# A change to a kernel

A Trainium2 kernel in Tile for eight cores. Each change is traced through the code before it is run; then its result is given, and at the end why.

## The inputs

From the reference program:

~~~python
kernel_name = 'mk_metaformer_d1_conv_nhwc256_r2_977fab'
~~~

The reference program's inputs, by name, type and shape, before any split over the cores:

~~~text
x: bfloat16 [4, 32, 32, 128]
L0_conv_w_offset: bfloat16 [3, 3, 128, 27]
L0_conv_b_offset: bfloat16 [27]
L0_conv_filt: bfloat16 [128, 128, 3, 3]
L0_ffn_gate_w: bfloat16 [128, 8]
L0_ffn_gate_b: bfloat16 [8]
L0_ffn_W1: bfloat16 [8, 128, 256]
L0_ffn_b1: bfloat16 [8, 256]
L0_ffn_W2: bfloat16 [8, 256, 128]
L0_ffn_b2: bfloat16 [8, 128]
~~~

## The kernel

This version passes the check below.

~~~python
import numpy as np
import concourse.bass as bass
from concourse import mybir
F32 = mybir.dt.float32
BF16 = mybir.dt.bfloat16
F16 = mybir.dt.float16
ALU = mybir.AluOpType
ACT = mybir.ActivationFunctionType
CORES = 8
TILES = 4
CHUNKS = 6
E = 8
def input_shard_spec():
    return {"x": (("core_a", "core_b"), None, None, None)}
def kernel(tc, ins, outs):
    nc = tc.nc
    out = outs[0]
    x = ins["x"].rearrange("b h w c -> (b h w) c")
    p = np.arange(128)
    a, w = p // 32, p % 32
    base = np.zeros((128, 27), np.float32)
    base[:, 0:9] = (a + 2)[:, None]
    base[:, 9:18] = w[:, None] + (np.arange(9) % 3)[None, :] - 1
    tie = np.tile(-1e-6 * np.arange(8, dtype=np.float32), (128, 1))
    const_np = np.concatenate(
        [
            np.eye(128, dtype=np.float32),
            base,
            np.tile(np.arange(32, dtype=np.float32), (128, 1)),
            tie,
            a[:, None],
            a[:, None] + 4,
            np.ones((128, 1)),
        ],
        axis=1,
    ).astype(np.float32)
    const_dram = nc.inline_tensor(np.ascontiguousarray(const_np), name="const_tab")
    flags_np = np.full((2, CHUNKS + 1), 1e-6, np.float32)
    flags_np[1, CHUNKS] = 16
    flags_np[0, CHUNKS] = 0
    flags_np[0, 0] = 3e38
    flags_np[1, CHUNKS - 1] = 3e38
    flags_dram = nc.inline_tensor(flags_np, name="flag_tab")
    zeros_dram = nc.inline_tensor(np.zeros((1, 1024), np.float32), name="zero_tab")
    with (
        tc.sbuf_pool(name="cst", bufs=1) as cst,
        tc.sbuf_pool(name="wk", bufs=2) as wk,
        tc.sbuf_pool(name="big", bufs=1) as big,
        tc.psum_pool(name="pA", bufs=1) as pA,
        tc.psum_pool(name="pB", bufs=4) as pB,
        tc.psum_pool(name="pO", bufs=1) as pO,
        tc.psum_pool(name="pC", bufs=2) as pC,
    ):
        nc.scalar.preload_act_table(ACT.Gelu)
        pid = nc.sync.partition_id()
        half = pid % 2
        xl = big.tile([128, CHUNKS, 128], BF16, name="xl")
        flags = cst.tile([128, CHUNKS + 1], F32, name="flags")
        cf = cst.tile([128, 198], F32, name="cf")
        woff = cst.tile([128, 9, 27], BF16, name="woff")
        boff = cst.tile([128, 27], BF16, name="boff")
        filt = cst.tile([128, 1152], BF16, name="filt")
        gw = cst.tile([128, 8], BF16, name="gw")
        gbb = cst.tile([128, 8], BF16, name="gbb")
        gwb = cst.tile([128, 8], BF16, name="gwb")
        w1b = cst.tile([128, 8, 256], BF16, name="w1b")
        b2p = cst.tile([128, 128], BF16, name="b2p")
        w1 = cst.tile([128, 8, 256], BF16, name="w1")
        w2 = cst.tile([128, 8, 2, 128], BF16, name="w2")
        warm = cst.tile([128, 512], BF16, name="warm")
        nc.vector.memset(warm[:], 0.5)
        for i in range(16):
            pw = pB.tile([128, 512], F32, name="pw", tag="B")
            nc.tensor.matmul(pw[:], lhsT=warm[:, 0:128], rhs=warm[:], start=True, stop=True)
        nc.scalar.dma_start(out=cf[:], in_=const_dram[:, :])
        nc.sync.dma_start(
            out=xl[:, 1:5, :], in_=x[bass.ds(half * 512, 512), :].rearrange("(j p) c -> p j c", p=128)
        )
        nc.sync.dma_start(
            out=xl[:, 0:6:5, :],
            in_=x[bass.ds(half * 384, 640), :].rearrange("(g p) c -> p g c", p=128)[:, 0:5:4, :],
        )
        nc.sync.dma_start(out=flags[:], in_=flags_dram[bass.ds(half, 1), :].broadcast_to([128, CHUNKS + 1]))
        nc.scalar.dma_start(out=woff[:], in_=ins["L0_conv_w_offset"].rearrange("i j c o -> c (i j) o"))
        nc.scalar.dma_start(
            out=boff[:], in_=ins["L0_conv_b_offset"].rearrange("(a o) -> a o", a=1).broadcast_to([128, 27])
        )
        nc.sync.dma_start(out=filt[:], in_=ins["L0_conv_filt"].rearrange("f c i j -> f (c i j)"))
        nc.sync.dma_start(out=w1[1:128], in_=ins["L0_ffn_W1"][:, 1:128, :].rearrange("e d h -> d e h"))
        nc.sync.dma_start(
            out=w1b[1:128],
            in_=ins["L0_ffn_W1"][:, 0:1, :].rearrange("e a h -> a e h").broadcast_to([127, 8, 256]),
        )
        nc.sync.dma_start(out=w1[0:1], in_=ins["L0_ffn_b1"].rearrange("(a e) h -> a e h", a=1))
        nc.sync.dma_start(
            out=w1b[0:1].rearrange("a e h -> a (e h)"), in_=zeros_dram[:, :].bitcast(BF16)
        )
        nc.sync.dma_start(out=gw[:], in_=ins["L0_ffn_gate_w"][:, :])
        nc.sync.dma_start(out=gwb[:], in_=ins["L0_ffn_gate_w"][0:1, :].broadcast_to([128, 8]))
        nc.sync.dma_start(
            out=gbb[:], in_=ins["L0_ffn_gate_b"].rearrange("(a o) -> a o", a=1).broadcast_to([128, 8])
        )
        nc.gpsimd.memset(b2p[:], 0.0)
        nc.sync.dma_start(out=b2p[0:8, :], in_=ins["L0_ffn_b2"][:, :])
        nc.sync.dma_start(out=w2[:], in_=ins["L0_ffn_W2"].rearrange("e (k h) d -> h e k d", k=2))
        ident = cst.tile([128, 128], F16, name="ident")
        identb = cst.tile([128, 128], BF16, name="identb")
        basec = cst.tile([128, 27], F32, name="basec")
        mhalf = cst.tile([128, 8], F32, name="mhalf")
        iota = cf[:, 155:187]
        lo_y, hi_y, ones = cf[:, 195:196], cf[:, 196:197], cf[:, 197:198]
        xT = [big.tile([128, CHUNKS, 4, 32], F16, name=f"xT{i}") for i in range(3)]
        xTr = [v[:].rearrange("c j r w -> c (j r) w") for v in xT]
        Z = [[big.tile([128, 3, 128], F16, name=f"Z{ki}_{j}") for j in range(5)] for ki in range(3)]
        filtT = cst.tile([128, 9, 128], F16, name="filtT")
        offA = big.tile([128, TILES, 27], F32, name="offA")
        off = [offA[:, t] for t in range(TILES)]
        mkA = big.tile([128, TILES, 9], F32, name="mkA")
        okA = big.tile([128, TILES, 9], F32, name="okA")
        tres = [big.tile([128, 2, 128], F32, name=f"tres{q}") for q in range(2)]
        res = big.tile([128, TILES, 128], F32, name="res")
        xn2T = [big.tile([128, 2, 128], F16, name=f"xn2T{q}") for q in range(2)]
        xn2s = [big.tile([128, 128], F16, name=f"xn2_{t}") for t in range(TILES)]
        cwp = [big.tile([128, 2, 128], F16, name=f"cwp{q}") for q in range(2)]
        cws = [big.tile([128, 2, 8], F32, name=f"cw{q}") for q in range(2)]
        w1c = cst.tile([128, 8, 256], F16, name="w1c")
        gwc = cst.tile([128, 8], F16, name="gwc")
        gbt = cst.tile([128, 8], F32, name="gbt")
        nc.gpsimd.memset(mhalf[:], -0.5)
        nc.gpsimd.memset(xTr[0][:, :, 0:1], 0.0)
        nc.gpsimd.memset(xTr[2][:, :, 31:32], 0.0)
        nc.gpsimd.tensor_copy(identb[:], cf[:, 0:128])
        GROUPS = [slice(1, 3), slice(3, 5), slice(0, 6, 5)]
        mv = [big.tile([128, 2, 2], F32, name=f"mv{g}") for g in range(3)]
        rs = [big.tile([128, 2], F32, name=f"rs{g}") for g in range(3)]
        nm = [big.tile([128, 2], F32, name=f"nm{g}") for g in range(3)]
        xn = [big.tile([128, 2, 128], F16, name=f"xn{g}") for g in range(3)]
        pxs, sts = [None] * 3, [None] * 3
        def ln_stats(g):
            xg = xl[:, GROUPS[g], :]
            st = wk.tile([128, 2, 6], F32, name="st")
            for i in range(2):
                nc.vector.bn_stats(st[:, i, :], xg[:, i, :])
            sts[g] = st
        def ln_rstd(g):
            for i in range(2):
                nc.vector.bn_aggr(mv[g][:, i, :], sts[g][:, i, :])
            if g < 2:
                nc.vector.tensor_scalar_add(rs[g][:], mv[g][:, :, 1], 1e-6)
            else:
                nc.vector.tensor_tensor(rs[g][:], mv[g][:, :, 1], flags[:, 0:6:5], ALU.add)
            nc.gpsimd.tensor_tensor(rs[g][:], rs[g][:], mhalf[:, 0:2], ALU.pow)
        def ln_norm(g, eng):
            xg = xl[:, GROUPS[g], :]
            nc.vector.scalar_tensor_tensor(nm[g][:], mv[g][:, :, 0], -1.0, rs[g][:], ALU.mult, ALU.mult)
            px = pB.tile([128, 2, 4, 32], F16, name="px", tag="B")
            for i in range(2):
                sc, bi = rs[g][:, i : i + 1], nm[g][:, i : i + 1]
                if eng is nc.scalar and i == 1:
                    nc.scalar.activation(xn[g][:, i, :], xg[:, i, :], ACT.Identity, bias=bi, scale=sc)
                else:
                    nc.vector.tensor_scalar(xn[g][:, i, :], xg[:, i, :], sc, bi, ALU.mult, ALU.add)
            for i in range(2):
                nc.tensor.transpose(px[:, i].rearrange("c r w -> c (r w)"), xn[g][:, i, :], ident[:])
            pxs[g] = px
        def ln_copy(g, copy):
            px, sl = pxs[g], GROUPS[g]
            copy(xT[0][:, sl, :, 1:32], px[:, :, :, 0:31])
            copy(xT[1][:, sl], px[:])
            copy(xT[2][:, sl, :, 0:31], px[:, :, :, 1:32])
        def filt_transposes():
            fv = filt[:].rearrange("f (c k) -> f k c", k=9)
            for g in range(3):
                pt = pB.tile([128, 3, 128], BF16, name="pt", tag="B")
                for k in range(3):
                    nc.tensor.transpose(pt[:, k, :], fv[:, 3 * g + k, :], identb[:])
                nc.scalar.copy(filtT[:, 3 * g : 3 * g + 3, :], pt[:])
        def make_off(t):
            po = pO.tile([128, 27], F32, name="po", tag="O")
            for k in range(9):
                ki, kj = divmod(k, 3)
                r = 4 * t + 3 + ki
                nc.tensor.matmul(
                    po[:],
                    lhsT=xTr[kj][:, r : r + 4, :].rearrange("c r w -> c (r w)"),
                    rhs=woff[:, k, :],
                    start=(k == 0),
                    stop=(k == 8),
                )
            nc.vector.tensor_add(off[t], po[:], basec[:])
            nc.scalar.activation(mkA[:, t], off[t][:, 18:27], ACT.Tanh, scale=0.5)
        def near_mask(t):
            nc.vector.tensor_scalar(okA[:, t], off[t][:, 0:9], lo_y, None, ALU.is_ge)
            nc.vector.scalar_tensor_tensor(okA[:, t], off[t][:, 0:9], hi_y, okA[:, t], ALU.is_le, ALU.mult)
        def make_z(j, ki):
            pz = pB.tile([128, 3, 128], F32, name="pz", tag="B")
            r = 4 * j + 1 + ki
            nc.tensor.matmul(
                pz[:],
                lhsT=xTr[1][:, r : r + 4, :].rearrange("c r w -> c (r w)"),
                rhs=filtT[:, 3 * ki : 3 * ki + 3, :],
                start=True,
                stop=True,
            )
            nc.scalar.copy(Z[ki][j][:], pz[:])
        SEQ = [1, 0, 2, 3]
        SLOT = {t: i % 2 for i, t in enumerate(SEQ)}
        dds = [big.tile([128, 9, 40], F32, name=f"dd{i}") for i in range(2)]
        mks = [big.tile([128, 9], F32, name=f"mk{i}") for i in range(2)]
        hhs = [big.tile([128, 9, 40], F16, name=f"hh{i}") for i in range(2)]
        hys = [big.tile([128, 9, 8, 2], F16, name=f"hy{i}") for i in range(2)]
        def hat_dist(t, eng, ks=slice(0, 9)):
            dd, n = dds[SLOT[t]][:, ks], ks.stop - ks.start
            eng.tensor_tensor(
                dd[:, :, 0:32],
                off[t][:, 9:18][:, ks].unsqueeze(2).to_broadcast([128, n, 32]),
                iota.unsqueeze(1).to_broadcast([128, n, 32]),
                ALU.subtract,
            )
            eng.tensor_tensor(
                dd[:, :, 32:40],
                off[t][:, 0:9][:, ks].unsqueeze(2).to_broadcast([128, n, 8]),
                iota[:, 0:8].unsqueeze(1).to_broadcast([128, n, 8]),
                ALU.subtract,
            )
            nc.scalar.activation(dd, dd, ACT.Abs)
        def hat_mask(t):
            nc.gpsimd.tensor_scalar(mkA[:, t], mkA[:, t], 0.5, 0.5, ALU.mult, ALU.add)
            nc.gpsimd.tensor_tensor(mks[SLOT[t]][:], mkA[:, t], okA[:, t], ALU.mult)
        def hat_weights(t, ks=slice(0, 9)):
            hh, hy, n = hhs[SLOT[t]][:, ks], hys[SLOT[t]][:, ks], ks.stop - ks.start
            nc.vector.tensor_scalar(hh, dds[SLOT[t]][:, ks], 1.0, -1.0, ALU.min, ALU.add)
            nc.vector.tensor_tensor(
                hy,
                hh[:, :, 32:40].unsqueeze(3).to_broadcast([128, n, 8, 2]),
                mks[SLOT[t]][:, ks].unsqueeze(2).unsqueeze(3).to_broadcast([128, n, 8, 2]),
                ALU.mult,
            )
        STEPS = [(t, ki) for t in SEQ for ki in range(3)]
        STs, pss, Ss, pcs = {}, {}, {}, {}
        def products(t, ki):
            hh, hy = hhs[SLOT[t]], hys[SLOT[t]]
            ST = wk.tile([128, 3, 8, 16, 2], F16, name="ST", bufs=4)
            for kj in (2, 0, 1):
                k = 3 * ki + kj
                eng = nc.gpsimd if kj == 2 and ki < 2 and (t, ki) != STEPS[0] else nc.vector
                eng.tensor_tensor(
                    ST[:, kj],
                    hy[:, k].unsqueeze(2).to_broadcast([128, 8, 16, 2]),
                    hh[:, k, 0:32].rearrange("p (a b) -> p a b", b=2).unsqueeze(1).to_broadcast([128, 8, 16, 2]),
                    ALU.mult,
                )
            STs[t, ki] = ST
        def transposes(t, ki):
            ps = pB.tile([128, 3, 2, 128], F16, name="ps", tag="B")
            for kj in range(3):
                for ch in range(2):
                    nc.tensor.transpose(
                        ps[:, kj, ch, :],
                        STs[t, ki][:, kj, 4 * ch : 4 * ch + 4].rearrange("p a b c -> p (a b c)"),
                        ident[:],
                    )
            s = wk.tile([128, 3, 2, 128], F16, name="S", bufs=4)
            if ki < 2:
                nc.scalar.copy(s[:], ps[:])
            else:
                nc.vector.tensor_copy(s[:], ps[:])
            Ss[t, ki] = s
        def gather(t, ki):
            if ki == 0:
                pcs[t] = pO.tile([128, 128], F32, name="pc", tag="O")
            for kj in range(3):
                for ch in range(2):
                    nc.tensor.matmul(
                        pcs[t][:],
                        lhsT=Ss[t, ki][:, kj, ch, :],
                        rhs=Z[ki][t + ch][:, kj, :],
                        start=(ki == 0 and kj == 0 and ch == 0),
                        stop=(ki == 2 and kj == 2 and ch == 1),
                    )
        ln2 = {}
        def residual(t):
            q, i = divmod(t, 2)
            nc.vector.tensor_add(tres[q][:, i, :], pcs[t][:], res[:, t, :])
        def ln2_stats(t):
            q, i = divmod(t, 2)
            tr = tres[q][:, i, :]
            st2 = wk.tile([128, 6], F32, name="st2")
            mv2 = wk.tile([128, 2], F32, name="mv2")
            nc.vector.bn_stats(st2[:], tr)
            nc.vector.bn_aggr(mv2[:], st2[:])
            rs2 = wk.tile([128, 1], F32, name="rs2")
            nc.vector.tensor_scalar_add(rs2[:], mv2[:, 1:2], 1e-5)
            nc.gpsimd.tensor_tensor(rs2[:], rs2[:], mhalf[:, 0:1], ALU.pow)
            ln2[t] = (mv2, rs2)
        def ln2_norm(t):
            q, i = divmod(t, 2)
            mv2, rs2 = ln2[t]
            nm2 = wk.tile([128, 1], F32, name="nm2")
            nc.vector.scalar_tensor_tensor(nm2[:], mv2[:, 0:1], -1.0, rs2[:], ALU.mult, ALU.mult)
            nc.vector.tensor_scalar(
                xn2s[t][:, 1:128], tres[q][:, i, 1:128], rs2[:], nm2[:], ALU.mult, ALU.add
            )
        def ln2_transpose(t):
            q, i = divmod(t, 2)
            pt2 = pA.tile([128, 128], F16, name="pt2", tag="A")
            nc.tensor.transpose(pt2[:], xn2s[t][:], ident[:])
            nc.scalar.copy(xn2T[q][:, i, :], pt2[:])
        lgs = [big.tile([128, 2, 8], F32, name=f"lg{q}") for q in range(2)]
        m8s = [big.tile([128, 2, 8], F32, name=f"m8{q}") for q in range(2)]
        ths = [big.tile([128, 2, 8], F32, name=f"th{q}") for q in range(2)]
        def gate_a(q):
            pg = pA.tile([128, 2, 8], F32, name="pg", tag="A")
            for i in range(2):
                nc.tensor.matmul(pg[:, i, :], lhsT=xn2T[q][:, i, :], rhs=gwc[:], start=True, stop=True)
            lg, m8, th = lgs[q], m8s[q], ths[q]
            nc.vector.tensor_tensor(lg[:], pg[:], gbt[:].unsqueeze(1).to_broadcast([128, 2, 8]), ALU.add)
            for i in range(2):
                nc.vector.max(m8[:, i, :], lg[:, i, :])
            z = wk.tile([128, 2, 8], F32, name="z")
            nc.vector.tensor_tensor(z[:], lg[:], m8[:, :, 0:1].to_broadcast([128, 2, 8]), ALU.subtract)
            nc.scalar.activation(th[:], z[:], ACT.Tanh, scale=0.5)
        def gate_b(q):
            lg, m8, th = lgs[q], m8s[q], ths[q]
            den = wk.tile([128, 2, 8], F32, name="den")
            nc.vector.tensor_scalar(den[:], th[:], -1.0, 1.0, ALU.mult, ALU.add)
            nc.vector.reciprocal(den[:], den[:])
            ex = wk.tile([128, 2, 8], F32, name="ex")
            nc.vector.scalar_tensor_tensor(ex[:], th[:], 1.0, den[:], ALU.add, ALU.mult)
            sm = wk.tile([128, 2], F32, name="sm")
            nc.vector.reduce_sum(sm[:], ex[:], axis=mybir.AxisListType.X)
            nc.vector.reciprocal(sm[:], sm[:])
            sel = wk.tile([128, 2, 8], F32, name="sel")
            for i in range(2):
                nc.vector.tensor_scalar(
                    sel[:, i, :], lg[:, i, :], m8[:, i, 1:2], sm[:, i : i + 1], ALU.is_ge, ALU.mult
                )
            nc.vector.tensor_mul(cws[q][:], sel[:], ex[:])
            nc.gpsimd.tensor_copy(cwp[q][:, :, 0:8], cws[q][:])
        paccs, cwTs = {}, {}
        def expert_bias(q):
            pct = pA.tile([128, 2, 128], F16, name="pct", tag="A")
            for i in range(2):
                nc.tensor.transpose(pct[:, i, :], cwp[q][:, i, :], ident[:])
            cwTs[q] = wk.tile([128, 2, 128], F16, name="cwT")
            nc.vector.tensor_copy(cwTs[q][:], pct[:])
        hs, mines = {}, {}
        def ffn_up(t, g):
            ph = pB.tile([128, 2, 2, 128], F32, name="ph", tag="B")
            for j in range(2):
                for kc in range(2):
                    nc.tensor.matmul(
                        ph[:, j, kc, :],
                        lhsT=w1c[:, 2 * g + j, 128 * kc : 128 * kc + 128],
                        rhs=xn2T[t // 2][:, t % 2, :],
                        start=True,
                        stop=True,
                    )
            h = wk.tile([128, 2, 2, 128], BF16, name="h", bufs=6)
            nc.scalar.activation(h[:], ph[:], ACT.Gelu)
            hs[t, g] = h
        def ffn_down(t, gs):
            q, i = divmod(t, 2)
            n = 2 * len(gs)
            py = pB.tile([128, n, 128], F32, name="py", tag="B")
            for j in range(n):
                h = hs[t, gs[j // 2]]
                for kc in range(2):
                    nc.tensor.matmul(
                        py[:, j, :],
                        lhsT=h[:, j % 2, kc, :],
                        rhs=w2[:, 2 * gs[0] + j, kc, :],
                        start=(kc == 0),
                        stop=(kc == 1),
                    )
            return py
        def ffn_sum(t, gs, last):
            q, i = divmod(t, 2)
            n = 2 * len(gs)
            py = ffn_down(t, gs)
            ys = wk.tile([128, n, 128], F16, name="ys")
            nc.vector.tensor_tensor(
                ys[:], py[:], cws[q][:, i, 2 * gs[0] : 2 * gs[0] + n].unsqueeze(2).to_broadcast([128, n, 128]), ALU.mult
            )
            for j in range(n):
                nc.tensor.matmul(
                    paccs[t][:], lhsT=ident[:], rhs=ys[:, j, :], start=False, stop=(last and j == n - 1)
                )
        def ffn(t):
            q, i = divmod(t, 2)
            mine = big.tile([128, 128], BF16, name=f"mine{t}")
            mines[t] = mine
            ffn_up(t, 0)
            ffn_up(t, 1)
            if t == SEQ[0]:
                expert_bias(0)
            if t == SEQ[2]:
                expert_bias(1)
            paccs[t] = pC.tile([128, 128], F32, name="pacc", tag="C")
            nc.tensor.matmul(paccs[t][:], lhsT=cwTs[q][:, i, :], rhs=b2p[:], start=True, stop=False)
            ffn_sum(t, [0, 1], False)
            ffn_up(t, 2)
            ffn_up(t, 3)
            if t != SEQ[-1]:
                ffn_sum(t, [2, 3], True)
                nc.vector.tensor_add(mine[:], paccs[t][:], tres[q][:, i, :])
            else:
                ffn_sum(t, [2], True)
                acc = wk.tile([128, 128], F32, name="acc")
                nc.vector.tensor_add(acc[:], paccs[t][:], tres[q][:, i, :])
                py = ffn_down(t, [3])
                for j in range(2):
                    nc.vector.scalar_tensor_tensor(
                        (mine if j else acc)[:], py[:, j, :], cws[q][:, i, 6 + j : 7 + j], acc[:], ALU.mult, ALU.add
                    )
        ov = out.rearrange("b h w c -> (b h w) c").rearrange("(r t p) c -> p t r c", r=8, t=TILES, p=128)
        def far_samples():
            bad = big.tile([128, TILES, 9], F32, name="bad")
            nc.vector.tensor_mul(bad[:], mkA[:], okA[:])
            nc.vector.tensor_sub(bad[:], mkA[:], bad[:])
            ya = big.tile([128, TILES, 9], F32, name="ya")
            for t in range(TILES):
                for ki in range(3):
                    nc.vector.tensor_scalar(
                        ya[:, t, 3 * ki : 3 * ki + 3],
                        off[t][:, 3 * ki : 3 * ki + 3],
                        flags[:, CHUNKS : CHUNKS + 1],
                        float(ki - 3 + 4 * t),
                        ALU.add,
                        ALU.add,
                    )
            hxa = big.tile([128, TILES, 9, 32], F16, name="hxa")
            for t in range(TILES):
                dx = wk.tile([128, 9, 32], F32, name="dx")
                nc.vector.tensor_tensor(
                    dx[:],
                    off[t][:, 9:18].unsqueeze(2).to_broadcast([128, 9, 32]),
                    iota.unsqueeze(1).to_broadcast([128, 9, 32]),
                    ALU.subtract,
                )
                nc.scalar.activation(dx[:], dx[:], ACT.Abs)
                nc.vector.tensor_scalar(hxa[:, t], dx[:], 1.0, -1.0, ALU.min, ALU.add)
            with tc.For_i(0, 8) as c:
                xc = wk.tile([128, 128], BF16, name="xc")
                nc.sync.dma_start(out=xc[:], in_=x[bass.ds(c * 128, 128), :])
                stc = wk.tile([128, 6], F32, name="stc")
                mvc = wk.tile([128, 2], F32, name="mvc")
                nc.vector.bn_stats(stc[:], xc[:])
                nc.vector.bn_aggr(mvc[:], stc[:])
                rsc = wk.tile([128, 1], F32, name="rsc")
                nc.vector.tensor_scalar_add(rsc[:], mvc[:, 1:2], 1e-6)
                nc.gpsimd.tensor_tensor(rsc[:], rsc[:], mhalf[:, 0:1], ALU.pow)
                nmc = wk.tile([128, 1], F32, name="nmc")
                nc.vector.scalar_tensor_tensor(nmc[:], mvc[:, 0:1], -1.0, rsc[:], ALU.mult, ALU.mult)
                xnc = wk.tile([128, 128], F16, name="xnc")
                nc.vector.tensor_scalar(xnc[:], xc[:], rsc[:], nmc[:], ALU.mult, ALU.add)
                pxc = pA.tile([128, 128], F16, name="pxc", tag="A")
                nc.tensor.transpose(pxc[:], xnc[:], ident[:])
                xcT = wk.tile([128, 128], F16, name="xcT")
                nc.vector.tensor_copy(xcT[:], pxc[:])
                zc = wk.tile([128, 9, 128], F16, name="zc")
                for ki in range(3):
                    pz = pB.tile([128, 3, 128], F32, name="pzc", tag="B")
                    nc.tensor.matmul(
                        pz[:], lhsT=xcT[:], rhs=filtT[:, 3 * ki : 3 * ki + 3, :], start=True, stop=True
                    )
                    nc.scalar.copy(zc[:, 3 * ki : 3 * ki + 3, :], pz[:])
                for t in range(TILES):
                    dy = wk.tile([128, 9, 4], F32, name="dy")
                    nc.vector.tensor_tensor(
                        dy[:],
                        ya[:, t].unsqueeze(2).to_broadcast([128, 9, 4]),
                        iota[:, 0:4].unsqueeze(1).to_broadcast([128, 9, 4]),
                        ALU.subtract,
                    )
                    nc.scalar.activation(dy[:], dy[:], ACT.Abs)
                    nc.vector.tensor_scalar(dy[:], dy[:], 1.0, -1.0, ALU.min, ALU.add)
                    hyc = wk.tile([128, 9, 4], F16, name="hyc")
                    nc.vector.tensor_tensor(
                        hyc[:], dy[:], bad[:, t].unsqueeze(2).to_broadcast([128, 9, 4]), ALU.mult
                    )
                    pf = pC.tile([128, 128], F32, name="pf", tag="C")
                    for ki in range(3):
                        SF = wk.tile([128, 3, 4, 32], F16, name="SF")
                        for kj in range(3):
                            k = 3 * ki + kj
                            nc.vector.tensor_tensor(
                                SF[:, kj],
                                hyc[:, k].unsqueeze(2).to_broadcast([128, 4, 32]),
                                hxa[:, t, k].unsqueeze(1).to_broadcast([128, 4, 32]),
                                ALU.mult,
                            )
                        psf = pB.tile([128, 3, 128], F16, name="psf", tag="B")
                        for kj in range(3):
                            nc.tensor.transpose(
                                psf[:, kj, :], SF[:, kj].rearrange("p a b -> p (a b)"), ident[:]
                            )
                        sf = wk.tile([128, 3, 128], F16, name="sf")
                        nc.scalar.copy(sf[:], psf[:])
                        for kj in range(3):
                            k = 3 * ki + kj
                            nc.tensor.matmul(
                                pf[:], lhsT=sf[:, kj, :], rhs=zc[:, k, :], start=(k == 0), stop=(k == 8)
                            )
                    nc.vector.tensor_add(res[:, t, :], res[:, t, :], pf[:])
                nc.vector.tensor_scalar_add(ya[:], ya[:], -4.0)
        ENG = mybir.EngineType
        with tc.manual_schedule(engines={ENG.DVE, ENG.Activation, ENG.Pool, ENG.PE}):
            ln_stats(0)
            ln_rstd(0)
            ln_stats(1)
            nc.vector.tensor_copy(ident[:], cf[:, 0:128])
            ln_rstd(1)
            nc.gpsimd.tensor_tensor(basec[:], cf[:, 128:155], boff[:], ALU.add)
            ln_norm(0, nc.scalar)
            ln_copy(0, nc.scalar.copy)
            ln_stats(2)
            ln_norm(1, nc.vector)
            filt_transposes()
            ln_rstd(2)
            ln_copy(1, nc.vector.tensor_copy)
            nc.gpsimd.tensor_copy(res[:], xl[:, 1:5, :])
            ln_norm(2, nc.scalar)
            make_off(1)
            hat_dist(1, nc.vector, slice(0, 3))
            near_mask(1)
            hat_mask(1)
            hat_weights(1, slice(0, 3))
            products(1, 0)
            hat_dist(1, nc.vector, slice(3, 9))
        ln_copy(2, nc.scalar.copy)
        for ki in range(3):
            make_z(1, ki)
            make_z(2, ki)
        hat_weights(1, slice(3, 9))
        make_off(0)
        near_mask(0)
        def ffn_consts():
            tc.keep_in_program_order(nc.gpsimd.tensor_tensor(gbt[:], cf[:, 187:195], gbb[:], ALU.add))
            tc.keep_in_program_order(nc.gpsimd.tensor_tensor(gwc[:], gw[:], gwb[:], ALU.subtract))
            for t in range(TILES):
                nc.gpsimd.memset(xn2s[t][:, 0:1], 1.0)
            for q in range(2):
                nc.gpsimd.memset(cwp[q][:], 0.0)
        def make_w1c(e, eng):
            tc.keep_in_program_order(
                eng.tensor_tensor(w1c[:, e, :], w1[:, e, :], w1b[:, e, :], ALU.subtract)
            )
        cnt = cst.tile([128, 1], F32, name="cnt")
        near = cst.tile([1, 1], mybir.dt.int32, name="near")
        def count_near():
            nc.vector.reduce_sum(cnt[:], okA[:].rearrange("p t k -> p (t k)"), axis=mybir.AxisListType.X)
            pn = pA.tile([1, 1], F32, name="pn", tag="A")
            nc.tensor.matmul(pn[:], lhsT=cnt[:], rhs=ones, start=True, stop=True)
            nc.vector.tensor_copy(near[:], pn[:])
        def step(g):
            t, ki = STEPS[g]
            idx = g // 3
            nxt = SEQ[idx + 1] if idx < 3 else None
            prv = SEQ[idx - 1] if idx else None
            if g + 1 < len(STEPS):
                products(*STEPS[g + 1])
            transposes(t, ki)
            if g:
                gather(*STEPS[g - 1])
            zj = {0: 0, 1: 3, 2: 4}.get(idx)
            if zj is not None:
                make_z(zj, ki)
            if nxt is not None:
                if ki == 0:
                    hat_dist(nxt, nc.gpsimd)
                    hat_mask(nxt)
                if ki == 1:
                    hat_weights(nxt)
            if prv is not None:
                if ki == 1:
                    residual(prv)
                    ln2_stats(prv)
                if ki == 2:
                    ln2_norm(prv)
                    ln2_transpose(prv)
            if g == 2:
                ffn_consts()
            if 1 <= g <= 8:
                make_w1c(g - 1, nc.vector)
        IF_STEP = 3
        for g in range(12):
            if g == IF_STEP:
                inside = nc.values_load(near[:], min_val=0, max_val=128 * 9 * TILES)
                with tc.If(inside < 128 * 9 * TILES):
                    far_samples()
            step(g)
            if g == 0:
                make_off(2)
                make_off(3)
            if g == 1:
                near_mask(2)
                near_mask(3)
                count_near()
            if g == 9:
                gate_a(0)
            if g == 10:
                gate_b(0)
        gather(*STEPS[11])
        residual(3)
        ln2_stats(3)
        ln2_norm(3)
        ln2_transpose(3)
        gate_a(1)
        gate_b(1)
        everys = {t: big.tile([128, CORES, 128], BF16, name=f"every{t}") for t in SEQ}
        with tc.collective(
            replica_groups=[list(range(8))], shared_outs=[everys[t][:] for t in SEQ], sems=TILES
        ) as cc:
            incs = {}
            def receive(k):
                t = SEQ[k]
                cc.wait_inc(cc.sems[k], incs[t], acquire=[everys[t][:]])
                nc.sync.dma_start(out=ov[:, t], in_=everys[t][:])
            for k, t in enumerate(SEQ):
                ffn(t)
                if k:
                    receive(k - 1)
                incs[t] = cc.remote_dma_broadcast_einops(
                    everys[t][:], mines[t][:], remote_sem=cc.sems[k], repeat="R p f -> S p R f"
                )
            receive(3)
~~~

## The check

Each version is built for the chip and then run in the instruction-level simulator with its race detector on. The run must end, and the outputs must be finite and agree with the reference within bounds. A version can fail by a data race, a semaphore race, a deadlock, NaN or inf, wrong values, a read of memory that it has not written, or a refusal by the build. The simulator fills memory that was never written with NaN and refuses most reads of bytes that still belong to an earlier tile. Tile gives a tile its slot at its first write; tiles of one tag take their slots in the order in which the code first writes them, while other ready work may be reordered; a deadlock over slots is found when the kernel is built.

## Change 1, to the kernel above

~~~diff
--- before.py
+++ after.py
@@ -176,7 +176,7 @@
                     nc.tensor.transpose(pt[:, k, :], fv[:, 3 * g + k, :], identb[:])
                 nc.scalar.copy(filtT[:, 3 * g : 3 * g + 3, :], pt[:])
         def make_off(t):
-            po = pO.tile([128, 27], F32, name="po", tag="O")
+            po = pC.tile([128, 27], F32, name="po", tag="C")
             for k in range(9):
                 ki, kj = divmod(k, 3)
                 r = 4 * t + 3 + ki
@@ -356,7 +356,7 @@
                         start=True,
                         stop=True,
                     )
-            h = wk.tile([128, 2, 2, 128], BF16, name="h", bufs=6)
+            h = wk.tile([128, 2, 2, 128], BF16, name="h", bufs=8)
             nc.scalar.activation(h[:], ph[:], ACT.Gelu)
             hs[t, g] = h
         def ffn_down(t, gs):
@@ -378,7 +378,7 @@
             q, i = divmod(t, 2)
             n = 2 * len(gs)
             py = ffn_down(t, gs)
-            ys = wk.tile([128, n, 128], F16, name="ys")
+            ys = wk.tile([128, n, 128], F16, name="ys", bufs=3)
             nc.vector.tensor_tensor(
                 ys[:], py[:], cws[q][:, i, 2 * gs[0] : 2 * gs[0] + n].unsqueeze(2).to_broadcast([128, n, 128]), ALU.mult
             )
@@ -386,33 +386,6 @@
                 nc.tensor.matmul(
                     paccs[t][:], lhsT=ident[:], rhs=ys[:, j, :], start=False, stop=(last and j == n - 1)
                 )
-        def ffn(t):
-            q, i = divmod(t, 2)
-            mine = big.tile([128, 128], BF16, name=f"mine{t}")
-            mines[t] = mine
-            ffn_up(t, 0)
-            ffn_up(t, 1)
-            if t == SEQ[0]:
-                expert_bias(0)
-            if t == SEQ[2]:
-                expert_bias(1)
-            paccs[t] = pC.tile([128, 128], F32, name="pacc", tag="C")
-            nc.tensor.matmul(paccs[t][:], lhsT=cwTs[q][:, i, :], rhs=b2p[:], start=True, stop=False)
-            ffn_sum(t, [0, 1], False)
-            ffn_up(t, 2)
-            ffn_up(t, 3)
-            if t != SEQ[-1]:
-                ffn_sum(t, [2, 3], True)
-                nc.vector.tensor_add(mine[:], paccs[t][:], tres[q][:, i, :])
-            else:
-                ffn_sum(t, [2], True)
-                acc = wk.tile([128, 128], F32, name="acc")
-                nc.vector.tensor_add(acc[:], paccs[t][:], tres[q][:, i, :])
-                py = ffn_down(t, [3])
-                for j in range(2):
-                    nc.vector.scalar_tensor_tensor(
-                        (mine if j else acc)[:], py[:, j, :], cws[q][:, i, 6 + j : 7 + j], acc[:], ALU.mult, ALU.add
-                    )
         ov = out.rearrange("b h w c -> (b h w) c").rearrange("(r t p) c -> p t r c", r=8, t=TILES, p=128)
         def far_samples():
             bad = big.tile([128, TILES, 9], F32, name="bad")
@@ -515,26 +488,21 @@
             ln_norm(0, nc.scalar)
             ln_copy(0, nc.scalar.copy)
             ln_stats(2)
+            filt_transposes()
             ln_norm(1, nc.vector)
-            filt_transposes()
             ln_rstd(2)
             ln_copy(1, nc.vector.tensor_copy)
             nc.gpsimd.tensor_copy(res[:], xl[:, 1:5, :])
-            ln_norm(2, nc.scalar)
             make_off(1)
             hat_dist(1, nc.vector, slice(0, 3))
+            hat_dist(1, nc.vector, slice(3, 9))
             near_mask(1)
             hat_mask(1)
+            make_z(1, 0)
+            make_z(2, 0)
             hat_weights(1, slice(0, 3))
             products(1, 0)
-            hat_dist(1, nc.vector, slice(3, 9))
-        ln_copy(2, nc.scalar.copy)
-        for ki in range(3):
-            make_z(1, ki)
-            make_z(2, ki)
-        hat_weights(1, slice(3, 9))
-        make_off(0)
-        near_mask(0)
+            hat_weights(1, slice(3, 9))
         def ffn_consts():
             tc.keep_in_program_order(nc.gpsimd.tensor_tensor(gbt[:], cf[:, 187:195], gbb[:], ALU.add))
             tc.keep_in_program_order(nc.gpsimd.tensor_tensor(gwc[:], gw[:], gwb[:], ALU.subtract))
@@ -563,15 +531,33 @@
             transposes(t, ki)
             if g:
                 gather(*STEPS[g - 1])
-            zj = {0: 0, 1: 3, 2: 4}.get(idx)
-            if zj is not None:
-                make_z(zj, ki)
-            if nxt is not None:
-                if ki == 0:
-                    hat_dist(nxt, nc.gpsimd)
-                    hat_mask(nxt)
-                if ki == 1:
-                    hat_weights(nxt)
+            for zj, zk in {
+                0: [(1, 1), (2, 1)],
+                1: [(1, 2), (2, 2), (0, 0)],
+                2: [(0, 1), (0, 2)],
+            }.get(g, [({1: 3, 2: 4}[idx], ki)] if idx in (1, 2) else []):
+                if g == 1 and zj == 0:
+                    make_off(0)
+                    near_mask(0)
+                    hat_dist(0, nc.gpsimd)
+                    hat_mask(0)
+                make_z(zj, zk)
+            if g == 0:
+                ln_norm(2, nc.vector)
+                ln_copy(2, nc.scalar.copy)
+            elif g == 1:
+                make_off(2)
+                make_off(3)
+                hat_weights(0)
+            elif g == 2:
+                near_mask(2)
+                near_mask(3)
+                count_near()
+            elif nxt is not None and ki == 0:
+                hat_dist(nxt, nc.gpsimd)
+                hat_mask(nxt)
+            elif nxt is not None and ki == 1:
+                hat_weights(nxt)
             if prv is not None:
                 if ki == 1:
                     residual(prv)
@@ -579,35 +565,53 @@
                 if ki == 2:
                     ln2_norm(prv)
                     ln2_transpose(prv)
-            if g == 2:
+            if g == 4:
                 ffn_consts()
             if 1 <= g <= 8:
                 make_w1c(g - 1, nc.vector)
-        IF_STEP = 3
+        def ffn_begin(t, gs):
+            for g in gs:
+                ffn_up(t, g)
+        def ffn_first(t):
+            paccs[t] = pC.tile([128, 128], F32, name="pacc", tag="C")
+            nc.tensor.matmul(paccs[t][:], lhsT=cwTs[t // 2][:, t % 2, :], rhs=b2p[:], start=True, stop=False)
+            ffn_sum(t, [0, 1], False)
+        def ffn_end(t):
+            q, i = divmod(t, 2)
+            mine = big.tile([128, 128], BF16, name=f"mine{t}")
+            mines[t] = mine
+            if t != SEQ[-1]:
+                ffn_sum(t, [2, 3], True)
+                nc.vector.tensor_add(mine[:], paccs[t][:], tres[q][:, i, :])
+            else:
+                ffn_sum(t, [2], True)
+                acc = wk.tile([128, 128], F32, name="acc")
+                nc.vector.tensor_add(acc[:], paccs[t][:], tres[q][:, i, :])
+                py = ffn_down(t, [3])
+                for j in range(2):
+                    nc.vector.scalar_tensor_tensor(
+                        (mine if j else acc)[:], py[:, j, :], cws[q][:, i, 6 + j : 7 + j], acc[:], ALU.mult, ALU.add
+                    )
+        IF_STEP = 4
         for g in range(12):
             if g == IF_STEP:
                 inside = nc.values_load(near[:], min_val=0, max_val=128 * 9 * TILES)
                 with tc.If(inside < 128 * 9 * TILES):
                     far_samples()
             step(g)
-            if g == 0:
-                make_off(2)
-                make_off(3)
-            if g == 1:
-                near_mask(2)
-                near_mask(3)
-                count_near()
             if g == 9:
+                ffn_begin(1, [0])
                 gate_a(0)
             if g == 10:
+                ffn_begin(1, [1])
                 gate_b(0)
+                expert_bias(0)
+            if g == 11:
+                ffn_first(1)
+                ffn_begin(1, [2, 3])
         gather(*STEPS[11])
         residual(3)
         ln2_stats(3)
-        ln2_norm(3)
-        ln2_transpose(3)
-        gate_a(1)
-        gate_b(1)
         everys = {t: big.tile([128, CORES, 128], BF16, name=f"every{t}") for t in SEQ}
         with tc.collective(
             replica_groups=[list(range(8))], shared_outs=[everys[t][:] for t in SEQ], sems=TILES
@@ -617,11 +621,34 @@
                 t = SEQ[k]
                 cc.wait_inc(cc.sems[k], incs[t], acquire=[everys[t][:]])
                 nc.sync.dma_start(out=ov[:, t], in_=everys[t][:])
-            for k, t in enumerate(SEQ):
-                ffn(t)
-                if k:
-                    receive(k - 1)
+            def share(k):
+                t = SEQ[k]
                 incs[t] = cc.remote_dma_broadcast_einops(
                     everys[t][:], mines[t][:], remote_sem=cc.sems[k], repeat="R p f -> S p R f"
                 )
+            ffn_end(1)
+            ln2_norm(3)
+            ln2_transpose(3)
+            share(0)
+            ffn_begin(0, [0, 1])
+            gate_a(1)
+            ffn_first(0)
+            gate_b(1)
+            ffn_begin(0, [2, 3])
+            expert_bias(1)
+            ffn_end(0)
+            receive(0)
+            share(1)
+            ffn_begin(2, [0, 1])
+            ffn_first(2)
+            ffn_begin(2, [2, 3])
+            ffn_end(2)
+            receive(1)
+            share(2)
+            ffn_begin(3, [0, 1])
+            ffn_first(3)
+            ffn_begin(3, [2, 3])
+            ffn_end(3)
+            receive(2)
+            share(3)
             receive(3)
~~~

### Trace

1. Diff in order.
 - `make_off` takes `po` from `pC` tag "C" (2 banks), not `pO`.
 - `h` gets 8 slots and `ys` gets 3.
 - `ffn` is deleted.
 - In the manual block, `filt_transposes` moves before `ln_norm(1)`. `ln_norm(2)` leaves the block. `hat_dist(1, 3:9)`, `make_z(1,0)`, `make_z(2,0)` and `hat_weights(1, 3:9)` are now inside it.
 - After the block, `ln_copy(2)`, the remaining `make_z` of 1 and 2, `make_off(0)` and `near_mask(0)` go.
 - `step` receives all of these, plus `make_off(2/3)`, the masks and `count_near`. `ffn_consts` moves to g=4.
 - `ffn` becomes `ffn_begin`, `ffn_first` and `ffn_end`. `IF_STEP` is 4.
 - Parts of tile 1's FFN go into g=9..11. `ln2_norm(3)`, the gates and the shares are reordered inside the collective.

2. PSUM space: pools hold 1+4+1+2 = 8 banks, as declared; no `bufs` of a PSUM pool changed. `po` is 27 fp32 = 108 bytes, inside one bank. SBUF grows by 2 slots of `h` (2*2*128*2 = 1 KiB each) and one of `ys` (1 KiB), 3 KiB in all. The large items (four weight tables of 4 KiB, Z 11.5 KiB, `everys` 8 KiB, ST and S 6 KiB each) leave the total far below the usable 208 KiB.

3. Manual block: does a slot of tag "B" wait on a later instruction of an in-order engine? First writes in the block are px0, pt0, pt1, pt2, px1, pz, pz over 4 slots. px1 needs px0 freed; `ln_copy(0, nc.scalar.copy)` precedes it. The two pz need pt0 and pt1, whose `nc.scalar.copy(filtT...)` stand earlier. Each of these releases stands ahead of the first write that needs its slot in program order, so no cycle forms. `st` has 2 slots; the third needs `ln_rstd(0)`, which precedes `ln_stats(2)`.

4. Do the block's reads have writers? `make_off(1)` has r = 7..9 and reads rows 7..12, chunks 1..3; groups 0 and 1 are copied by then. `make_z(1,0)` reads rows 5..8 and `make_z(2,0)` rows 9..12, again chunks 1..3. `filtT` is filled earlier. `hat_weights(1, 0:3)` reads `mks`, written by `hat_mask(1)`; `okA` comes from `near_mask(1)` before it. `products(1,0)` uses k = 0..2, covered by that slice. All are closed by lines above them.

5. Group 2 (chunks 0 and 5) now reaches xT only at g=0, by `ln_norm(2, nc.vector)` and `ln_copy(2, nc.scalar.copy)`. Who reads those chunks earlier? At g=0 the loop makes (1,1) rows 6..9 and (2,1) rows 10..13: chunks 1..3 only. At g=1: (1,2) rows 7..10, (2,2) rows 11..14, then `make_off(0)` rows 3..8 and (0,0) rows 1..4, both after the copy. `make_off(3)` reaches row 20 (chunk 5) at g=1. `make_off(2)` stops at row 16. The last, `make_z(4,2)` at g=8, reads rows 19..22. `rs[2]` is ready from `ln_rstd(2)` in the block.

6. Does each `gather` find its Z? `gather(*STEPS[g-1])` stands before the make_z loop, so Z must come from an earlier step.
 - g=1: Z[0][1], Z[0][2] from the block. g=2: Z[1][1], Z[1][2] from g=0. g=3: Z[2][1], Z[2][2] from g=1.
 - g=4: Z[0][0] from g=1. g=5 and 6: Z[1][0], Z[2][0] from g=2.
 - g=7..9: Z[ki][3] from the default list at g=3..5. g=10, 11 and the gather after the loop: Z[ki][4] from g=6..8.
 The default expression indexes `{1: 3, 2: 4}[idx]` only when idx is 1 or 2, so g=0 and g=9 raise nothing.

7. Masks and hats. For tile 0 at g=1: `make_off`, `near_mask`, `hat_dist`, `hat_mask`, then `hat_weights(0)`; first use is `products(0,0)` at g=2. For tile 2: off at g=1, mask at g=2, `hat_dist`/`hat_mask` at g=3, weights at g=4, `products(2,0)` at g=5. For tile 3: g=6, 7, used at g=8. Slot 0 of `hhs` is rewritten at g=4, after `products(1,2)` at g=1; the language's WAR tracking covers this. `count_near` at g=2 follows all four `near_mask` calls, and `values_load(near)` is before g=4.

8. Far branch at g=4: `far_samples` multiplies `mkA`, which `hat_mask` turns from tanh to sigmoid. Tile 3 is still raw tanh there. Is this a new fault? Before, with IF at 3, tiles 2 and 3 were both raw; now `hat_mask(2)` at g=3 precedes it, so exposure shrinks. Whether the inputs take the branch is not printed, but the change makes no tile worse. `res` is updated before `residual(1)`, which is at g=4 after the If. Tag "C" in the branch (`pf`) needs the `po` slots; all four `po` are read by `tensor_add` in g≤1.

9. Tag "O" with one slot: at g=4 `gather(0,0)` first writes pc of tile 0, while `residual(1)`, last reader of the old pc, is later in program order. Can it hang? `residual(1)` depends only on `gather(1,2)` (g=3) and `res`, sits on DVE, and this region is not under manual schedule, so the scheduler may issue it while PE's gather waits. The pinned `make_w1c(3)` on DVE stands after `residual(1)`; `make_w1c(2)` and everything before need no pc of tile 0. The same holds at g=7 and g=10. No cycle.

10. `ffn_consts` at g=4: first reader of `xn2s[1][:, 0:1]` is `ln2_transpose(1)` at g=5. `gwc` and `gbt` are read at g=9, `cwp` is written at g=10. Pinned GpSimd work before it (hat_dist(2), the pow) needs nothing later. `w1c` experts 0..7 are done by g=8; `ffn_begin(1,[0])` is at g=9 with `xn2T[0][:, 1]` from g=5.

11. FFN split. `gate_a(0)` at g=9 has tiles 0 (g=8) and 1. `expert_bias(0)` follows `gate_b(0)`; `ffn_first(1)` at g=11 follows it. `ln2_transpose(3)` comes before `gate_a(1)`; tile 2 was transposed at g=11. `expert_bias(1)` precedes `ffn_first(2)`. Tag "A" has one bank: pt2, pg and pct are each read by an operation needing no later "A" tile. Tag "C" holds pacc1 and pacc0; pacc2 needs pacc1 freed by `ffn_end(1)`, earlier. `h` needs at most 4 per token tile out of 8.

12. Accumulation: pacc opens with `start=True` on its own bank, and the work interleaved between `ffn_first(1)` and `ffn_end(1)` uses other banks. The PSUM page says a start clears bits only in its own bank and quadrants, so the open group is safe. In py each chain of `kc` finishes before the next starts.

13. Collective: `share(k)` follows `ffn_end` of SEQ[k], so `mines[t]` exists; `receive(k)` still comes before `share(k+1)` and after `share(k)`, with one semaphore each. The sequence of waits and broadcasts equals the removed loop's. `ln2[3]` was filled before; `rs2` and `mv2` have two slots and no later writer. The internals of `tc.collective` are not printed.

14. Weighing: no read precedes its writer, no slot waits on itself, and no operand moved to an illegal memory. The riskiest new access is chunk 0 and 5 of xT, read by `make_off(0)` and `make_off(3)` at g=1; `ln_copy(2, nc.scalar.copy)` at g=0 closes it. The forecast is a pass, with leftover doubt over scheduler slots around the If and the pinned instructions.

Verdict before the run: it passes the check (chance of passing: 85 in 100).

### Result

The version passed the check.

## Why change 1 passed

A near version deadlocked:

~~~text
concourse.bass_interp.DeadlockException: Deadlock detected!
Tile po_406 (needed by I-407, InstMatmult from kernel.py::183) is waiting for a slot of tag 'O' of pool 'pO' (bufs=1); all of that tag's slots are held by pc_393.
If the tiles on a line above must be live at the same time, raise bufs= for their tag or give some of them another tag.
Core 0, ins I-408, InstMatmult from kernel.py::183 deadlocked waiting for instruction I-407, InstMatmult from kernel.py::183 to start in instruction I-408
Core 0, ins I-409, InstMatmult from kernel.py::183 deadlocked waiting for instruction I-408, InstMatmult from kernel.py::183 to start in instruction I-409
[cut]
~~~

From that version to this one:

~~~diff
--- before.py
+++ after.py
@@ -177,5 +177,5 @@
                 nc.scalar.copy(filtT[:, 3 * g : 3 * g + 3, :], pt[:])
         def make_off(t):
-            po = pO.tile([128, 27], F32, name="po", tag="O")
+            po = pC.tile([128, 27], F32, name="po", tag="C")
             for k in range(9):
                 ki, kj = divmod(k, 3)
~~~

The place most likely to break is the bank that `make_off` uses. Change 1 moves `make_off(0)`, `make_off(2)` and `make_off(3)` into `step(1)`, behind `gather(*STEPS[g - 1])`, whose `gather(1, 0)` first writes `pcs[1]`. That tile keeps the single slot of tag "O" until `residual(1)` at g=4.

`residual(1)` reads `res`, which `far_samples` may rewrite inside the `If` before step 4. The `If` needs `near`, so `count_near`, `okA` for all four tiles, and therefore the very `po` tiles still to come. With `po` in tag "O" this is a cycle, and no reordering undoes it.

The near version's message shows its slot half: `po_406` waits for tag 'O', held by `pc_393`. The message gives no tile index, but the code's order does: the next `pc` is first written at g=4, after every `po`, so the holder is `pcs[1]`, and the first `po` behind it is that of `make_off(0)`. The differing line, `po = pC.tile([128, 27], F32, name="po", tag="C")`, takes two banks that only earlier `po` tiles used; `tensor_add(off[t], po[:], basec[:])` frees each.

The kernel before the change kept `po` in "O" safely: `make_off(2)` and `make_off(3)` ran after `step(0)`, ahead of the first `pc`. The deciding rule, a tile waiting until its tag's slot is released, comes from the message; the cycle comes from the code.

On a chip. No chip run of this version is shown, and a pass in the simulator leaves that open.

The trace in hindsight. The forecast was right. Steps 8 and 9 came nearest: step 8 notes all four `po` are consumed by g≤1 in tag "C", and step 9 tests `pc` against `pc` in "O". Neither asks what `po` in "O" would do, though `residual(1)`, `res`, the `If` and `near` make that the central risk. Step 1 lists `hat_dist(1, 3:9)` among the calls now inside the manual block, though it already stood there and only moved up. Step 2 says "Z 11.5 KiB": 15 tiles of 768 bytes are 11520 bytes, 11.25 KiB. Step 10 says "Pinned GpSimd work before it (hat_dist(2), the pow)": at g=3 and g=4 these lie outside the manual block, and `keep_in_program_order` wraps only `gbt`, `gwc` and the `w1c` subtractions. Step 13 compares the printed order of shares and receives, which is unchanged; the collective's internals are not printed. The pass settles, for the build and simulator, step 14's doubt over slots around the `If`.

To carry over. When a change moves a producer behind the first write of a long-lived tile of the same single-slot PSUM tag, follow that tile's release through every condition it waits on, including a branch whose condition needs the moved producer.
